# A change to a kernel

A Trainium2 kernel in raw Bass. Each change is traced through the code before it is run; then its result is given, and at the end why.

## The inputs

From the reference program:

~~~python
kernel_name = 'mk_xattn_ffn_d2_seqx_r8_1f17cd'
~~~

The reference program's inputs, by name, type and shape:

~~~text
x: float32 [8, 128, 512]
ctx_4096: float32 [8, 128, 512]
mask_1x1xSxS2_ff0: float32 [1, 1, 128, 128]
L0_xattn_Wq: float32 [512, 512]
L0_xattn_bq: float32 [512]
L0_xattn_Wk: float32 [512, 512]
L0_xattn_bk: float32 [512]
L0_ffn_W: float32 [512, 512]
L0_ffn_b: float32 [512]
L0_ffn_A: float32 [64, 512]
L0_ffn_B: float32 [512, 64]
L0_ffn_gate_w: float32 [4, 512]
L0_ffn_gate_b: float32 [4]
L1_xattn_q_proj_w: float32 [4096, 512]
L1_xattn_k_proj_w: float32 [1024, 512]
L1_xattn_v_proj_w: float32 [1024, 512]
L1_xattn_o_proj_w: float32 [512, 4096]
L1_xattn_q_norm_w: float32 [128]
L1_xattn_k_norm_w: float32 [128]
L1_ffn_gate_w: int32 [512, 1792]
L1_ffn_gate_z: int32 [4, 1792]
L1_ffn_gate_s: float32 [4, 1792]
L1_ffn_up_w: int32 [512, 1792]
L1_ffn_up_z: int32 [4, 1792]
L1_ffn_up_s: float32 [4, 1792]
L1_ffn_down_w: int32 [1792, 512]
L1_ffn_down_z: int32 [14, 512]
L1_ffn_down_s: float32 [14, 512]
~~~

## The kernel

This version passes the check below. Parts that the changes do not touch are left out, as marked.

~~~python
from contextlib import ExitStack
import concourse.bass as bass
from concourse import mybir
F32 = mybir.dt.float32
F32R = mybir.dt.float32r
I32 = mybir.dt.int32
ALU = mybir.AluOpType
ACT = mybir.ActivationFunctionType
AX_X = mybir.AxisListType.X
P = 128
T = 8
HALF = T // 2
D = 512
KT = D // P
TOK = T * P
NKV = 8
REP = 4
RANKS = (8, 16, 32, 64)
# ... lines 19 to 27 left out
WQ0, WKEY, WFFN, WVAL = 12, 16, 24, 28
WGRP = 36
# ... lines 30 to 33 left out
STEPS = NKV * T
DONE = T + STEPS
BODY = 2 * T
def cross_attention_ffn(nc, x, ctx, ctxT, wk0, wq0, bqk, wkey, wffn, wval, agT, bTb, gate_b, norm_w, mask,
                        wqo, ffn_w, ffn_z, ffn_s, out):
    with ExitStack() as stack:
        def sb(name, shape, dt=F32):
            return stack.enter_context(nc.sbuf_tensor(name, shape, dt))
        def sem(name):
            return stack.enter_context(nc.semaphore(name))
        resid = sb("resid", [P, T, D])
        xnT_hi = sb("xnT_hi", [P, KT, TOK], F32R)
        xnT_lo = sb("xnT_lo", [P, KT, TOK], F32R)
        split = sb("split", [P, 4, 2 * KT * D], F32R)
        kv = sb("kv", [P, 2 * T * KT * 2 * P])
        raw = sb("raw", [P, 2, D])
        tb = sb("tb", [P, 2 * D])
        land = sb("land", [P, 2, 2 * D])
        headT = sb("headT", [P, D])
# ... lines 53 to 59 left out
        ident = sb("ident", [P, P])
        mask_sb = sb("mask_sb", [P, P])
        mhalf = sb("mhalf", [P, T])
        eps = sb("eps", [P, T])
        eps_sum = sb("eps_sum", [P, REP])
        bias = sb("bias", [P, 2 * KT])
        nw = sb("nw", [P, 2])
        wqk = sb("wqk", [P, 1])
# ... lines 68 to 75 left out
        ssq = sb("ssq", [P, 2, REP])
        msq = sb("msq", [P, 2, REP])
        rms = sb("rms", [P, 4, REP])
        nmax = sb("nmax", [P, T])
        rsum = sb("rsum", [P, T])
        rinv = sb("rinv", [P, T])
        sc = sb("sc", [P, T, NR])
# ... lines 83 to 88 stand in the diff
            return raw[:, i, :] if i < 2 else land[:, 1, (i - 2) * D:(i - 1) * D]
        QUART = KT * TOK
        q0T = kv[:, 0:QUART].rearrange("p (m n) -> p m n", m=KT)
        k0T = kv[:, QUART:2 * QUART].rearrange("p (m n) -> p m n", m=KT)
        ctxn = kv[:, 2 * QUART:3 * QUART].rearrange("p (b n) -> p b n", b=T)
        xnT32 = kv[:, 3 * QUART:4 * QUART].rearrange("p (m n) -> p m n", m=KT)
        o = 2 * QUART
        hs = kv[:, o:o + T * RMAX].rearrange("p (b n) -> p b n", b=T)
        hmT = kv[0:RMAX + 1, o + T * RMAX:o + T * RMAX + TOK]
# ... lines 98 to 104 stand in the diff
        def unit_raw(par, which):
            a = (2 * par + which) * UW
            return kv[:, a:a + UW]
        def gated(par):
            a = 4 * UW + par * TOK
            return kv[:, a:a + TOK]
        accT = kv[:, 2 * QUART:3 * QUART].rearrange("p (c n) -> p c n", c=KT)
        upped, tmp_a, tmp_b, tmp_c = (kv[:, 3 * QUART + k * TOK:3 * QUART + (k + 1) * TOK] for k in range(4))
        hidden = tb[:]
        def unit_w(par, part):
            return split[:, 1 - par, part * D:(part + 1) * D]
        def unit_h(par, part):
            a = (2 * par + part) * TOK
            return split[:, 2:4, :].rearrange("p b n -> p (b n)")[:, a:a + TOK]
        def wbuf(b, part):
            return split[:, b, part * KT * D:(part + 1) * KT * D].rearrange("p (m n) -> p m n", m=KT)
        def ctxT_half(h, part):
            return wbuf(2 + h, part)
# ... lines 123 to 129 stand in the diff
                k, h = c // 3, c % 3 - 1
                if h < 0:
                    return wbuf(0, part)[:, k, :]
                return ctxT_half(h, part)[:, k, :]
            if c < WKEY:
                return wbuf(1, part)[:, c - WQ0, :]
            if c < WFFN:
                return wbuf((c - WKEY) // KT, part)[:, c % KT, :]
            if c < WVAL:
                return wbuf(0, part)[:, c - WFFN, :]
            if c < WGRP:
                return wbuf(1 - (c - WVAL) // KT, part)[:, c % KT, :]
            g, k = divmod(c - WGRP, 2 * KT)
            return wbuf((WQ_BUF if k < KT else WO_BUF)[g % 2], part)[:, k % KT, :]
        def chunk_raw(c):
            if c < FIRST:
                return kv[:, 3 * QUART + c * D:3 * QUART + (c + 1) * D]
            return raw_slot(c % RING)
        p0T = (headT, prob)
        def as32(ap):
            return ap.bitcast(F32)
        def heads(ap):
            return ap.rearrange("p (h n) -> p h n", h=REP)
        def over(col, n):
            return col.unsqueeze(2).to_broadcast([P, col.shape[1], n])
        def tile(t):
            return slice(t * P, (t + 1) * P)
# ... lines 157 to 166 stand in the diff
            return land[:, c % 2, :].rearrange("p (b s h a) -> p b s h a", b=KT, s=2, h=REP)[:, :, which]
        def by_head(ap):
            return ap.rearrange("p (h b a) -> p b h a", h=REP, b=KT)
        pair = [stack.enter_context(nc.psum_tensor(f"pair{i}", [P, 2 * D], F32)) for i in range(4)]
        bank = [pair[i // 2][:, i % 2 * D:(i % 2 + 1) * D] for i in range(8)]
# ... lines 172 to 178 left out
        s_wqk = sem("wqk_ready")
# ... lines 180 to 192 left out
        s_xlo = sem("ln_lo")
# ... lines 194 to 201 left out
        s_pe0 = sem("probs0_copied")
        s_pv0 = sem("pv0")
        s_at0 = sem("attended0")
        s_ka = sem("key_product")
        s_ks = sem("key_squares")
# ... lines 207 to 214 stand in the diff
        s_one = sem("ones_row")
        s_he = sem("lora_copied")
        s_w = sem("ffn0_product")
        s_add = sem("resid_added")
# ... lines 219 to 226 left out
        s_qt = sem("q_copied")
        s_bw = sem("blocks_written")
        s_br = sem("blocks_landed")
        s_c = sem("scores")
# ... lines 231 to 243 left out
        s_uw = [sem("unit_loaded0"), sem("unit_loaded1")]
# ... lines 245 to 268 left out
        def lo_done(eng, c):
            if isinstance(c, int) and c < WQ0 and c % 3:
                eng.wait_ge(s_loc, c - c // 3)
            elif isinstance(c, int) and c < WQ0:
                eng.wait_ge(s_lo, c // 3 + 1)
            elif isinstance(c, int) and c < WGRP + KT:
                eng.wait_ge(s_lo, c - WQ0 + KT + 1)
            elif isinstance(c, int) and c == WGRP + POOL_EARLY:
                eng.wait_ge(s_lo, WGRP + KT - WQ0 + KT + 1)
            elif isinstance(c, int) and c < WGRP + LATE:
                eng.wait_ge(s_elo, c - WGRP - KT + 1 - (c > WGRP + POOL_EARLY))
            else:
                eng.wait_ge(s_lo, c - WQ0 + KT + 1 - (LATE - KT - 1))
        def at(p, k):
            return k if p is None else BODY * p + k
# ... lines 284 to 293 left out
        LAST = UNITS - 1
# ... lines 295 to 320 left out
        def _(sp):
            def load(c, src):
                if c >= FIRST + RING:
                    lo_done(sp, c - RING)
                sp.dma_start(chunk_raw(c), src).then_inc(s_first[c] if c < FIRST else s_raw[c % RING], 16)
            for k in range(KT):
                load(3 * k, wk0[k])
                for h in range(2):
                    load(3 * k + 1 + h, ctxT[k, :, h * D:(h + 1) * D])
                if k in (1, 2):
                    half = slice(HALF * (k - 1), HALF * k)
                    sp.dma_start(resid[:, half, :], x[half].rearrange("b p d -> p b d")).then_inc(s_x[k - 1], 16)
# ... lines 333 to 348 stand in the diff
                lo_done(sp, WGRP + n - (2 if n >= KT + 2 else KT))
                sp.dma_start(raw[:, n % 2, :], wqo[n]).then_inc(s_wq[n % 2], 16)
            def bounce_columns(c):
                return slice(0 if c < STEPS else P, 2 * P if c >= PLAG else P)
            def bounce_write(c):
                cols = bounce_columns(c)
                if c < STEPS:
                    sp.wait_ge(s_tq, c + 1)
                if c >= PLAG:
                    sp.wait_ge(s_tp, c - PLAG + 1)
                if c >= 2:
                    sp.wait_ge(s_br, 16 * (c - 1))
                for quad in range(KT):
                    rows = slice(32 * quad, 32 * (quad + 1))
                    sp.dma_start(scr[c % 2][:, :, quad, cols].rearrange("d e c -> e d c"),
                                 tb[rows, :].rearrange("e (d c) -> e d c", d=KT)[:, :, cols]).then_inc(s_bw, 16)
            def bounce_read(c):
                cols = bounce_columns(c)
                sp.wait_ge(s_bw, 16 * KT * (c + 1))
                if c >= 2:
                    sp.wait_ge(s_qt, min(c - 1, STEPS))
                if c >= PLAG + 2:
                    sp.wait_ge(s_ptl, c - PLAG - 1)
                sp.dma_start(land[:, c % 2, :].rearrange("p (b c) -> p b c", b=KT)[:, :, cols],
                             scr[c % 2].rearrange("d e b c -> (d e) b c")[:, :, cols]).then_inc(s_br, 16)
# ... lines 374 to 387 left out
            def load_part(i, par, which):
                src = (ffn_w[i], ffn_z[bass.ds(i, 1), :].to_broadcast([P, UW]))[which]
                sp.dma_start(unit_raw(par, which).bitcast(I32), src).then_inc(s_uw[par], 16)
            for j in range(-LEAD, STEPS - 2):
                step(j)
                if j in FIRST_UNITS:
                    par, which = FIRST_UNITS[j]
                    sp.wait_ge(s_c, T * -(-(par + 1) * 2 * UW // TOK))
                    load_part(par, par, which)
            with sp.Fori(0, UNITS // 2 - 1) as p:
                for u in range(2):
                    sp.wait_ge(s_uu, 2 * p + u + 1)
                    sp.wait_ge(s_ud, 2 * p + u + 1)
                    for which in range(2):
                        load_part(2 * p + u + 2, u, which)
            for t in range(T):
                by_pool = sum(k <= t for k in OUT_POOL)
                if t in OUT_POOL:
                    sp.wait_ge(s_po, by_pool)
                else:
                    sp.wait_ge(s_add, DONE + t + 1 - by_pool)
                sp.dma_start(out[t], resid[:, t, :]).then_inc(s_out, 16)
            sp.wait_ge(s_out, 16 * T)
        @block.gpsimd
        def _(pool):
            pool.memset(ident[:], 0.0).then_inc(s_const, 1)
            pool.memset(mhalf[:], -0.5).then_inc(s_const, 1)
# ... lines 415 to 417 left out
            pool.affine_select(out=ident[:], in_=ident[:], compare_op=ALU.not_equal, fill=1.0, base=0,
# ... lines 419 to 424 left out
            def ln_rstd(k, h):
                n = 2 * k + h
                first, end = LN_GROUPS[h] if k == 3 else (HALF * h, HALF * (h + 1))
                cols, size = slice(first, end), end - first
                pool.wait_ge(s_ag, T * k + end)
                pool.tensor_tensor(veps[:, cols], mv[:, cols, 1], eps[:, 0:size], ALU.add).then_inc(s_ve, 1)
                pool.wait_ge(s_ve, n + 1)
                pool.tensor_tensor(rstd[:, cols], veps[:, cols], mhalf[:, 0:size], ALU.pow).then_inc(s_rstd, 1)
            def rms_of(par, n, s_in, s_mid, s_done):
# ... lines 434 to 440 stand in the diff
            lo(3 * 2)
            lo(3 * 3)
            ln_rstd(0, 1)
            for c in range(WQ0, WFFN):
                lo(c)
            for m in range(2 * T):
                rms_of(m % 2, m + 1, s_ks, s_km, s_kr)
                if m in (1, 3):
                    ln_rstd(1, m // 2)
                if T + 1 <= m < T + 1 + KT:
                    lo(WFFN + m - (T + 1))
            for c in range(WVAL, WVAL + 2 * KT):
# ... lines 453 to 455 left out
            for c in range(WGRP, WGRP + KT):
                lo(c)
            def sub(i, p, cols, done):
                n, par = unit_at(p, i), i % 2
                turn = n // 2 if p is None else p + i // 2
                zero = unit_raw(par, 1)[:, cols].bitcast(I32)
                pool.wait_ge(s_uw[par], 32 * (turn + 1))
                pool.tensor_tensor(zero, unit_raw(par, 0)[:, cols].bitcast(I32), zero, ALU.subtract).then_inc(done, 1)
# ... lines 464 to 469 left out
            def hidden_lo(i, p):
                n, par = unit_at(p, i), i % 2
                pool.wait_ge(s_hh, n + 1)
                pool.tensor_tensor(unit_h(par, 1), hidden, as32(unit_h(par, 0)), ALU.subtract).then_inc(s_hl, 1)
# ... lines 474 to 493 left out
            def weight_lo(n, p):
                pool.wait_ge(s_wh, at(p, n) - KT + 1)
                pool.tensor_tensor(chunk_dst(WGRP + n, 1), raw[:, n % 2, :], as32(chunk_dst(WGRP + n, 0)),
                                   ALU.subtract).then_inc(s_lo, 1)
            def step(j, p):
                def valid(k):
                    return 0 <= k and (p is not None or k < STEPS)
                if valid(j + 3):
                    i = j + 3
                    pool.wait_ge(s_ri, at(p, i) + 1)
                    pool.tensor_tensor(heads(prob[:]), heads(prob[:]), over(rinv[:, 0:REP], P), ALU.mult)\
                        .then_inc(s_pn, 1)
                if valid(j + LEAD - 1):
# ... lines 507 to 509 left out
                    pool.tensor_tensor(msq[:, i % 2, :], ssq[:, i % 2, :], eps_sum[:], ALU.add).then_inc(s_ms, 1)
# ... lines 511 to 513 left out
                    pool.tensor_tensor(rms[:, i % 4, :], msq[:, i % 2, :], mhalf[:, 0:REP], ALU.pow).then_inc(s_rr, 1)
# ... lines 515 to 577 left out
        def _(act):
            def hi(c):
# ... lines 580 to 584 left out
                act.activation(chunk_dst(c, 0), chunk_raw(c), ACT.Copy).then_inc(s_hi, 1)
            def ln_hi(k, t, keep=False):
# ... lines 587 to 589 left out
                if keep:
                    act.activation(xnT32[:, :, tile(t)], src, ACT.Copy)
                act.activation(xnT_hi[:, :, tile(t)], src, ACT.Copy).then_inc(s_xhi, 1)
            for c in range(WQ0):
# ... lines 594 to 596 left out
            hi(WQ0)
            act.wait_ge(s_small, 80)
            for n in range(4 * KT):
# ... lines 600 to 607 left out
                if 1 <= n < KT:
                    hi(WQ0 + n)
                if 2 * KT <= n < 3 * KT:
                    hi(WKEY + n - 2 * KT)
            for c in range(WKEY + KT, WFFN):
                hi(c)
            p0 = norm[:].rearrange("p a n -> p (a n)")
            for b in range(T):
                act.wait_ge(s_nm0, b // HALF + 1)
                act.activation(p0[:, tile(b)], bank[4 + b // HALF][:, tile(b % HALF)], ACT.Exp,
                               bias=nmax[:, b:b + 1], scale=SCALE0, accum_out=rsum[:, b:b + 1]).then_inc(s_ex0, 1)
            for h in range(2):
                act.wait_ge(s_pt0, HALF * (h + 1))
                act.activation(p0T[h][:], bank[h][:], ACT.Copy).then_inc(s_pe0, 1)
            def squares(src, par, s_done):
                for h in range(REP):
# ... lines 624 to 646 stand in the diff
                if c == WVAL:
                    act.wait_ge(s_ka, 2 * T)
                hi(c)
            for h in range(2):
                act.wait_ge(s_ht, HALF * (h + 1))
                act.activation(hmT[0:RMAX, h * D:(h + 1) * D], bank[4 + h][0:RMAX, :], ACT.Copy).then_inc(s_he, 1)
            act.wait_ge(s_w, T)
            for c in range(WVAL + KT, WGRP):
                hi(c)
            def copy_values(m):
                act.wait_ge(s_v, m + 1)
                vb, t = divmod(m, T)
                act.activation(val[:, t * NKV * P + vb * D:t * NKV * P + (vb + 1) * D], bank[6 + m % 2][:],
                               ACT.Copy).then_inc(s_ve1, 1)
            for m in range(T + 3):
# ... lines 662 to 664 left out
                for c in ((WGRP, WGRP + 1, WGRP + 2), (WGRP + 3,))[m - T + 1] if T - 1 <= m <= T else ():
                    hi(c)
            def weight_hi(n, p):
                turn = (n - KT) // 2 + 1 if p is None else BODY // 2 * p + (n - KT) // 2 + 1
# ... lines 669 to 676 left out
                act.activation(chunk_dst(WGRP + n, 0), raw[:, n % 2, :], ACT.Copy).then_inc(s_wh, 1)
            def step(j, p):
                def valid(k):
                    return 0 <= k and (p is not None or k < STEPS)
                if valid(j):
# ... lines 682 to 684 left out
                    act.activation(aoT_hi[:], bank[6][:], ACT.Copy).then_inc(s_ah, 1)
                if valid(j + LEAD - 1):
# ... lines 687 to 692 left out
                    for h in range(REP):
# ... lines 694 to 700 left out
                if p is not None or 0 <= j < STEPS - 10:
                    weight_hi(10 + j, p)
                if valid(j + LEAD - 1):
                    i = j + LEAD - 1
# ... lines 705 to 711 stand in the diff
                    if i >= 1 or p is not None:
                        act.wait_ge(s_e, at(p, i))
                    act.activation(vcur_hi[:], val[:, bass.ds(g * P + (i % T) * NKV * P, P)], ACT.Copy)\
                        .then_inc(s_vh, 1)
# ... lines 716 to 718 left out
                if valid(j + 2):
# ... lines 720 to 723 left out
                    act.activation(by_head(probT_hi[:]), landed(i + PLAG, 1), ACT.Copy).then_inc(s_pt, 1)
                if valid(j + 4):
# ... lines 726 to 729 left out
                    for h in range(REP):
# ... lines 731 to 733 left out
            def ready(i, p, cols, part, done):
                act.activation(unit_w(i % 2, part), unit_raw(i % 2, 1)[:, cols].bitcast(I32), ACT.Copy).then_inc(done, 1)
# ... lines 736 to 754 left out
            with act.Fori(0, STEPS // BODY - 1) as p:
                for j in range(WARM, WARM + BODY):
                    step(j, p)
            for j in range(STEPS - BODY + WARM, STEPS):
# ... lines 759 to 779 left out
            def first(h, which):
# ... lines 781 to 783 left out
                for k in range(2):
                    act.wait_ge(s_it, 2 * KT * h + KT * which + k + 1)
                    act.activation((dst, tmp)[k][:, half(h)], bank[src[k]][:], ACT.Copy,
                                   scale=gu_s[:, 0, KT * which + k:KT * which + k + 1]).then_inc(s_ta, 1)
            def silu(i, p, cols=slice(0, TOK)):
                act.activation(gated(i % 2)[:, cols], gated(i % 2)[:, cols], ACT.Silu).then_inc(s_si, 1)
            def take(i, p, pos, dst, scale):
                act.wait_ge(s_it, item(unit_at(p, i), pos))
                act.activation(dst, pair[pos % 4][:], ACT.Copy, scale=scale).then_inc(s_ta, 1)
            def hidden_hi(i, p):
                n, par = unit_at(p, i), i % 2
                act.wait_ge(s_hm, n + 2)
                act.activation(unit_h(par, 0), hidden, ACT.Copy).then_inc(s_hh, 1)
            def unit(i, p):
                n, par = unit_at(p, i), i % 2
# ... lines 799 to 851 left out
            def last_hi(h):
                act.wait_ge(s_hm, UNITS + 1 + h)
                act.activation(unit_h(LAST % 2, 0)[:, half(h)], hidden[:, half(h)], ACT.Copy).then_inc(s_hh, 1)
# ... lines 855 to 859 left out
            act.activation(tmp_b, pair[13 % 4][:], ACT.Copy, scale=down_s[:, 1 - LAST % 2, 3:4]).then_inc(s_ta, 1)
            act.wait_ge(s_ds, UNITS)
            for e, (h, c) in enumerate(((0, 0), (0, 3), (1, 0))):
# ... lines 863 to 865 left out
                act.activation((tmp_a if c == 0 else tmp_c)[:, half(h)], bank[last_bank(c, h)][:], ACT.Copy,
                               scale=down_s[:, LAST % 2, c:c + 1]).then_inc(s_ta, 1)
            for e, t in enumerate(OUT_POOL):
                act.wait_ge(s_ot, t + 1)
                act.activation(out_tmp(e), bank[out_bank(t)][:], ACT.Copy).then_inc(s_oc, 1)
        @block.vector
        def _(dve):
            def ln_tile_stats(t):
                dve.bn_stats(st[:, t, :], resid[:, t, :]).then_inc(s_st, 1)
            def ln_stats(k, h, first=None, end=None, done=0):
                first, end = HALF * h if first is None else first, HALF * (h + 1) if end is None else end
                for t in range(first + done, end):
                    ln_tile_stats(t)
                ln_aggr(k, first, end)
            def ln_aggr(k, first, end):
                for t in range(first, end):
                    dve.wait_ge(s_st, T * k + t + 1)
                    dve.bn_aggr(mv[:, t, :], st[:, t, :]).then_inc(s_ag, 1)
            def ln_norm(k, t):
                n = T * k + t
                group = [h for h, (first, _) in enumerate(LN_GROUPS) if t >= first][-1] if k == 3 else t // HALF
# ... lines 887 to 889 left out
                dve.tensor_scalar(ln_buf(k, t), resid[:, t, :], mv[:, t, 0:1], rstd[:, t:t + 1],
                                  ALU.subtract, ALU.mult).then_inc(s_xn, 1)
            def ln_lo(k, t):
                n = T * k + t
                dve.wait_ge(s_xhi, n + 1)
                dve.tensor_tensor(xnT_lo[:, :, tile(t)], ln_bank(k, t)[:].rearrange("p (m n) -> p m n", m=KT),
                                  as32(xnT_hi[:, :, tile(t)]), ALU.subtract).then_inc(s_xlo, 1)
# ... lines 897 to 910 left out
            dve.tensor_tensor(wqk[:], nw[:, 0:1], nw[:, 1:2], ALU.mult).then_inc(s_wqk, 1)
# ... lines 912 to 915 left out
            for h in range(2):
                cols = slice(HALF * h, HALF * (h + 1))
                dve.wait_ge(s_sc0, HALF * (h + 1))
                dve.tensor_reduce(rinv[:, cols], heads(bank[4 + h][:]), AX_X, ALU.max).then_inc(s_mx0, 1)
                dve.wait_ge(s_mx0, h + 1)
                dve.tensor_scalar(nmax[:, cols], rinv[:, cols], -SCALE0, None, ALU.mult).then_inc(s_nm0, 1)
            dve.wait_ge(s_nm0, 2)
            for h in range(2):
                cols = slice(HALF * h, HALF * (h + 1))
                dve.wait_ge(s_ex0, HALF * (h + 1))
# ... lines 926 to 940 stand in the diff
                                         in1=resid[:, b, :], op0=ALU.mult, op1=ALU.add).then_inc(s_at0, 1)
            for m in range(2, 2 * T + 1):
# ... lines 943 to 952 stand in the diff
                if m == 4:
                    ln_stats(1, 1, done=2)
                if m == 6:
# ... lines 956 to 958 left out
            for h in range(2):
                cols = slice(HALF * h, HALF * (h + 1))
                src = bank[6 + h][:, 0:HALF * (RMAX + NR)].rearrange("p (b n) -> p b n", b=HALF)
                dve.wait_ge(s_h, HALF * (h + 1))
                dve.tensor_copy(hs[:, cols, :], src[:, :, 0:RMAX])
                dve.tensor_tensor(sc[:, cols, :], src[:, :, RMAX:RMAX + NR],
# ... lines 965 to 974 left out
            for r in range(1, NR):
                rows = slice(RANKS[r - 1], RANKS[r])
                dve.tensor_tensor(hs[:, :, rows], hs[:, :, rows],
                                  ind[:, :, r - 1:r].to_broadcast([P, T, RANKS[r] - RANKS[r - 1]]), ALU.mult)\
# ... lines 979 to 993 left out
            def early_lo(n):
                dve.wait_ge(s_wh, n - KT + 1)
                dve.tensor_tensor(chunk_dst(WGRP + n, 1), raw[:, n % 2, :], as32(chunk_dst(WGRP + n, 0)),
                                  ALU.subtract).then_inc(s_elo, 1)
            def step(j, p):
                def valid(k):
                    return 0 <= k and (p is not None or k < STEPS)
                if valid(j + 3):
# ... lines 1002 to 1004 left out
                    dve.reciprocal(rinv[:, 0:REP], rsum[:, 0:REP]).then_inc(s_ri, 1)
# ... lines 1006 to 1010 left out
                if valid(j + 3):
# ... lines 1012 to 1014 left out
                    dve.transpose(blocks_of(1), split32(prob[:])).then_inc(s_tp, 1)
                if valid(j + LEAD):
# ... lines 1017 to 1020 left out
                    dve.transpose(blocks_of(0), split32(bank[i % 2][:])).then_inc(s_tq, 1)
                if valid(j + 4):
                    i = j + 4
                    n = at(p, i)
                    dve.wait_ge(s_c, n + 1)
                    dve.wait_ge(s_rr, n + 1)
                    for h in range(REP):
                        cur = bank[2 + i % 2][:, tile(h)]
# ... lines 1029 to 1064 left out
            def take(i, p, pos, dst, scale, acc, in_place=False):
                cur = pair[pos % 4][:]
# ... lines 1067 to 1070 left out
            def take_down(i, p, pos, c, first):
                n = unit_at(p, i)
                owner = n - (1 if pos > 4 else 2)
                scale = down_s[:, (i - (1 if pos > 4 else 2)) % 2, c:c + 1]
                dve.wait_ge(s_ds, owner + 1)
                if first:
                    dve.wait_ge(s_it, item(n, pos))
                    dve.tensor_scalar(accT[:, c, :], pair[pos % 4][:], scale, None, ALU.mult).then_inc(s_tv, 1)
                else:
                    take(i, p, pos, accT[:, c, :], scale, accT[:, c, :])
            def times_silu(i, cols, src, done):
                dve.tensor_tensor(hidden[:, cols], src, gated(i % 2)[:, cols], ALU.mult).then_inc(s_hm, 1)
            def unit(i, p):
                n, par = unit_at(p, i), i % 2
                g = gated(par)
                def scale(k):
# ... lines 1087 to 1111 left out
            def first_take(h, k, src, dst, in_place=False):
                which = 0 if dst is not upped else 1
                dve.wait_ge(s_it, 2 * KT * h + KT * which + k + 1)
                cur = bank[src][:]
# ... lines 1116 to 1129 left out
            g0 = gated(0)
# ... lines 1131 to 1150 left out
            def last_sum(h):
                cur = bank[2 * (10 % 4) + h][:]
# ... lines 1153 to 1155 left out
                dve.scalar_tensor_tensor(out=cur, in0=cur, scalar=gu_s[:, LAST % 2, 2 * KT - 1:2 * KT],
                                         in1=upped[:, half(h)], op0=ALU.mult, op1=ALU.add).then_inc(s_u3, 1)
# ... lines 1158 to 1170 left out
            dve.scalar_tensor_tensor(out=accT[:, 2, :], in0=pair[12 % 4][:], scalar=down_s[:, 1 - LAST % 2, 2:3],
                                     in1=accT[:, 2, :], op0=ALU.mult, op1=ALU.add).then_inc(s_tv, 1)
            dve.wait_ge(s_ds, UNITS)
            for h, c in ((0, 1), (0, 2), (1, 3), (1, 1), (1, 2)):
# ... lines 1175 to 1179 left out
                dve.scalar_tensor_tensor(out=dst, in0=bank[last_bank(c, h)][:], scalar=down_s[:, LAST % 2, c:c + 1],
                                         in1=dst, op0=ALU.mult, op1=ALU.add).then_inc(s_tv, 1)
# ... lines 1182 to 1187 left out
        def _(pe):
            def three(dst, l_hi, l_lo, r_hi, r_lo, first, last):
                pe.matmul(dst, l_hi, r_hi, start=first, stop=False)
                pe.matmul(dst, l_hi, r_lo, start=False, stop=False)
                return pe.matmul(dst, l_lo, r_hi, start=False, stop=last)
            def ln_transpose(k, t):
# ... lines 1194 to 1199 left out
                elif k == 3 and t >= HALF:
                    pe.wait_ge(s_xlo, n - 3)
                elif n >= 2 and not (k == 3 and t < HALF):
                    pe.wait_ge(s_xlo, n - 1)
                for m in range(KT):
                    done = pe.transpose(ln_bank(k, t)[:, tile(m)], ln_buf(k, t)[:, tile(m)], ident[:])
                done.then_inc(s_xt, 1)
            pe.wait_ge(s_const, 5)
            def kq0(n, k):
# ... lines 1209 to 1212 left out
                done = three(bank[KQ_BANK[n % 6]][:], wbuf(is_q, 0)[:, k, tile(m)], wbuf(is_q, 1)[:, k, tile(m)],
# ... lines 1214 to 1216 left out
            for k in range(KT):
                lo_done(pe, 3 * k)
                lo_done(pe, 3 * k + 1)
                for n in (0, 2, 4, 1, 3, 5) if k == 0 else range(6):
                    if n == 1:
                        lo_done(pe, 3 * k + 2)
# ... lines 1223 to 1227 left out
            for n in range(6, 4 * KT):
                if n == 2 * KT:
                    lo_done(pe, WKEY - 1)
                    pe.wait_ge(s_xlo, T)
# ... lines 1232 to 1238 left out
                    done = pe.matmul(bank[4 + b // HALF][:, tile(b % HALF)], q0T[:, m, tile(b)], k0T[:, m, tile(b)],
                                     start=(m == 0), stop=(m == KT - 1))
                done.then_inc(s_sc0, 1)
            def keys(m):
# ... lines 1243 to 1252 stand in the diff
            p0 = norm[:].rearrange("p a n -> p (a n)")
            for b in range(T):
                pe.wait_ge(s_ex0, b + 1)
                pe.transpose(bank[b // HALF][:, tile(b % HALF)], p0[:, tile(b)], ident[:]).then_inc(s_pt0, 1)
            keys(1)
# ... lines 1258 to 1263 stand in the diff
                          start=True, stop=True).then_inc(s_pv0, 1)
            def dense(t):
# ... lines 1266 to 1291 stand in the diff
                    c = (t % HALF) * (RMAX + NR)
                    done = pe.matmul(bank[6 + t // HALF][:, c:c + RMAX + NR], xnT32[:, k, tile(t)], ag_sb[:, k, :],
                                     start=(k == 0), stop=(k == KT - 1))
# ... lines 1295 to 1301 stand in the diff
            for t in range(T):
                pe.transpose(bank[4 + t // HALF][0:RMAX, tile(t % HALF)], hs[:, t, :], ident[:]).then_inc(s_ht, 1)
            pe.wait_ge(s_he, 1)
            pe.wait_ge(s_one, 1)
# ... lines 1306 to 1308 left out
            for t in range(HALF, T):
                pe.wait_ge(s_add, t - HALF + 1)
                dense(t)
                routed(t)
            def values(m):
                vb, t = divmod(m, T)
                if t == 0:
                    lo_done(pe, WVAL + KT * (vb + 1) - 1)
                if m >= 2:
                    pe.wait_ge(s_ve1, m - 1)
                for k in range(KT):
                    done = three(bank[6 + m % 2][:], ctxT_tile(t, 0, k), ctxT_tile(t, 1, k),
# ... lines 1321 to 1330 left out
            def first(h, which, k, b):
                product(bank[b][:], unit_w(0, which)[:, tile(k)], xnT_hi[:, k, half(h)], xnT_lo[:, k, half(h)])\
                    .then_inc(s_it, 1)
            def both(i, p, q, kind, k):
                par = i % 2
                for h in range(2):
                    if kind in "GU":
                        w, r_hi, r_lo = unit_w(par, 0 if kind == "G" else 1), xnT_hi[:, k, half(h)], xnT_lo[:, k, half(h)]
                    else:
                        w, r_hi, r_lo = unit_w(par, 2), unit_h(par, 0)[:, half(h)], unit_h(par, 1)[:, half(h)]
# ... lines 1341 to 1349 left out
            def unit(i, p):
                n = unit_at(p, i)
                for pos, (kind, k) in enumerate(ORDER):
# ... lines 1353 to 1375 left out
                    if kind == "D" and k == 0:
                        pe.wait_ge(s_ud, n)
                        pe.wait_ge(s_hl, n)
                    both(i - {"G": 0, "U": 0, "D": 1, "E": 2}[kind], p, pos % 4, kind, k)
            def step(j, p):
# ... lines 1381 to 1384 left out
                if valid(j + LEAD):
                    i = j + LEAD
                    n, t = at(p, i), i % T
                    if t == 0:
                        lo_done(pe, WGRP + n + KT - 1)
                    if i == T and p is None:
                        lo_done(pe, WGRP + LATE - 1)
                    if i < T and p is None:
                        pe.wait_ge(s_xlo, 2 * T + t + 1)
# ... lines 1394 to 1397 left out
                    for k in range(KT):
                        done = three(bank[i % 2][:], xnT_hi[:, k, tile(t)], xnT_lo[:, k, tile(t)],
                                     wbuf(b, 0)[:, k, :], wbuf(b, 1)[:, k, :], k == 0, k == KT - 1)
                    done.then_inc(s_a, 1)
                for m in VALUES_AT.get(j, ()) if p is None and j < -2 else ():
                    values(m)
# ... lines 1404 to 1416 stand in the diff
                    n = at(p, i)
                    if i == 0 and p is None:
                        pe.wait_ge(s_ve1, 2 * T - 1)
                    pe.wait_ge(s_ptl, n + 1)
# ... lines 1421 to 1423 left out
                    three(bank[6][:], vcur_hi[:], vcur_lo[:], probT_hi[:], probT_lo[:], True, True)\
# ... lines 1425 to 1430 left out
                if valid(j):
                    n, t = at(p, j), j % T
                    if t == 0:
                        lo_done(pe, WGRP + n + 2 * KT - 1)
# ... lines 1435 to 1439 left out
                    for h in range(REP):
                        done = three(bank[7][:], aoT_hi[:, tile(h)], aoT_lo[:, tile(h)],
                                     wbuf(b, 0)[:, h, :], wbuf(b, 1)[:, h, :], h == 0, h == REP - 1)
# ... lines 1443 to 1446 left out
                if p is None and j == STEPS - 2:
                    pe.wait_ge(s_ex, STEPS)
                    pe.wait_ge(s_ug, 1)
                    pe.wait_ge(s_xlo, 3 * T + HALF)
                    for k in range(KT):
                        first(0, 0, k, k)
            for j in range(-LEAD, WARM):
                step(j, None)
            with pe.Fori(0, STEPS // BODY - 1) as p:
                for j in range(WARM, WARM + BODY):
                    step(j, p)
            for j in range(STEPS - BODY + WARM, STEPS):
# ... lines 1459 to 1462 left out
            first(0, 1, 0, 6)
            ln_transpose(3, T - 2)
            for k in range(1, 3):
                pe.wait_ge(s_xlo, 3 * T + HALF + k)
                first(0, 1, k, 3 + k)
            ln_transpose(3, T - 1)
            pe.wait_ge(s_ta, 3)
            first(0, 1, 3, 6)
            pe.wait_ge(s_xlo, 4 * T)
            for k, b in enumerate((1, 2, 3, 7)):
# ... lines 1473 to 1476 left out
                first(1, 0, k, b)
            for k, b in enumerate((0, 4, 5, 6)):
# ... lines 1479 to 1484 left out
                first(1, 1, k, b)
# ... lines 1486 to 1510 left out
            for t in range(T):
# ... lines 1512 to 1516 left out
                for c in range(KT):
                    done = pe.transpose(bank[out_bank(t)][:, tile(c)], accT[:, c, tile(t)], ident[:])
                done.then_inc(s_ot, 1)
def _program(nc, shapes):
    args = {n: nc.dram_tensor(f"in_{n}_dram", s, d, kind="ExternalInput").ap() for n, s, d in shapes}
    args["out"] = nc.dram_tensor("out_0_dram", (T, P, D), F32, kind="ExternalOutput").ap()
    cross_attention_ffn(nc, **args)
def kernel(**inputs):
# ... lines 1525 to 1528 left out
    def rows(w):
        return w.T
    def blocks(w, n):
        return w.reshape(-1, P, w.shape[1] // n, n).transpose(2, 0, 1, 3)
    def units(w):
        return w.reshape(KT, P, UNITS, P).transpose(2, 1, 0, 3).reshape(UNITS, P, D)
    def unit_rows(w):
        return w.reshape(KT, UNITS, P).transpose(1, 0, 2).reshape(UNITS, D)
    laid = {
        "x": a["x"],
        "ctx": a["ctx_4096"],
        "ctxT": a["ctx_4096"].reshape(TOK, D).T.reshape(KT, P, TOK),
# ... lines 1541 to 1547 stand in the diff
            .reshape(KT, P, RMAX + NR).transpose(1, 0, 2),
        "bTb": np.concatenate([rows(a["L0_ffn_B"]), a["L0_ffn_b"][None]], 0),
        "gate_b": a["L0_ffn_gate_b"][None],
        "norm_w": np.stack([a["L1_xattn_q_norm_w"], a["L1_xattn_k_norm_w"]], 1),
        "mask": a["mask_1x1xSxS2_ff0"][0, 0],
        "wqo": np.concatenate([blocks(rows(a["L1_xattn_q_proj_w"]), D),
                               rows(a["L1_xattn_o_proj_w"]).reshape(NKV, REP, P, D)], 1).reshape(-1, P, D),
        "ffn_w": np.concatenate([units(a["L1_ffn_gate_w"]), units(a["L1_ffn_up_w"]),
                                 a["L1_ffn_down_w"].reshape(UNITS, P, D)], 2),
        "ffn_z": np.concatenate([unit_rows(a["L1_ffn_gate_z"]), unit_rows(a["L1_ffn_up_z"]),
                                 a["L1_ffn_down_z"]], 1),
        "ffn_s": np.concatenate([a["L1_ffn_gate_s"].reshape(KT, UNITS, P).transpose(2, 1, 0),
                                 a["L1_ffn_up_s"].reshape(KT, UNITS, P).transpose(2, 1, 0),
                                 a["L1_ffn_down_s"].reshape(UNITS, KT, P).transpose(2, 0, 1)], 2),
# ... lines 1562 to 1567 left out
~~~

## The check

Each version is built for the chip and then run in the instruction-level simulator with its race detector on. The run must end, and the outputs must be finite and agree with the reference within bounds. A version can fail by a data race, a semaphore race, a deadlock, NaN or inf, wrong values, a read of memory that it has not written, or a refusal by the build. The simulator fills memory that was never written with NaN and refuses most reads of bytes that still belong to an earlier tile.

## Change 1, to the kernel above

~~~diff
--- before.py
+++ after.py
@@ -83,6 +83,7 @@
         pmax = sb("pmax", [P, T, NR])
         ind = sb("ind", [P, T, NR - 1])
         scr = nc.dram_tensor("block_bounce", (2, KT, 32, KT, 2 * P), F32, kind="Internal").ap()
+        key_scr = nc.dram_tensor("key_bounce", (4, KT, 32, KT, P), F32, kind="Internal").ap()
         norm = tb[:].rearrange("p (a n) -> p a n", a=2)
         score, sq = land[:, 0, 0:D], land[:, 0, D:2 * D]
         def raw_slot(i):
@@ -98,7 +99,13 @@
         o += T * RMAX + TOK
         btb_sb = kv[0:RMAX + 1, o:o + D]
         ag_sb = kv[:, o + D:o + D + KT * (RMAX + NR)].rearrange("p (m n) -> p m n", m=KT)
-        keyT = kv[:, 0:2 * QUART]
+        def key_tile(m):
+            return kv[:, m * D:(m + 1) * D]
+        def key_columns(g, t):
+            u, h = g % 2, g // 2
+            return key_tile(u * T + t).rearrange("p (b c) -> p b c", b=KT)[:, :, h * 32:(h + 1) * 32]
+        def key_columns_at(p, u, h, t):
+            return key_tile(u * T + t).rearrange("p (b c) -> p b c", b=KT)[:, :, bass.ds(p * 32 + h * 32, 32)]
         val = kv[:, 2 * QUART:4 * QUART]
         UW = 3 * D
         GATE, UP, DOWN = (slice(k * D, (k + 1) * D) for k in range(3))
@@ -123,7 +130,8 @@
         def ctxT_tile(t, part, k):
             return ctxT_half(t // HALF, part)[:, k, (t % HALF) * P:(t % HALF + 1) * P]
         KQ_BANK = (0, 1, 2, 3, 6, 7)
-        PV_BANK = (2, 3, 4, 5)
+        PV_BANK = (2, 3, 0, 1)
+        KEY_BANK = (6, 7, 4, 5)
         WQ_BUF, WO_BUF = (1, 0), (2, 3)
         def chunk_dst(c, part):
             if c < WQ0:
@@ -157,10 +165,14 @@
         def ln_buf(k, t):
             return kv[:, 2 * QUART + t * D:2 * QUART + (t + 1) * D] if k == 3 else (headT, score)[t % 2][:]
         def ln_bank(k, t):
-            return bank[(4, 5, 0, 1, 4, 5, 7, 0)[t] if k == 3 else 4 + t % 2]
+            return bank[(4, 5, 0, 1, 4, 5, 7, 0)[t] if k == 3 else (2 if k == 1 else 4) + t % 2]
         LN_GROUPS = ((0, HALF), (HALF, HALF + 2), (HALF + 2, T - 1), (T - 1, T))
         def split32(ap):
             return ap.rearrange("p (h d e) -> p d h e", h=REP, d=KT)
+        def turned(m):
+            return tb[:, m % 2 * D:(m % 2 + 1) * D]
+        def by_block(ap):
+            return ap.rearrange("p (d h a) -> p d h a", d=KT, h=REP)
         def blocks_of(which):
             return tb[:].rearrange("p (d s h a) -> p d s h a", d=KT, s=2, h=REP)[:, :, which]
         def landed(c, which):
@@ -207,8 +219,9 @@
         s_km = sem("key_meansq")
         s_kr = sem("key_rms")
         s_kn = sem("key_normed")
-        s_kt = sem("key_transposed")
-        s_ke = sem("key_copied")
+        s_kt = sem("key_blocks_turned")
+        s_kw = [sem("key_blocks_written0"), sem("key_blocks_written1")]
+        s_kl = [sem("key_landed0"), sem("key_landed1")]
         s_h = sem("lora_down_product")
         s_rt = sem("routing_chain")
         s_ht = sem("lora_transposed")
@@ -333,16 +346,41 @@
             for dst, src in ((bias, bqk), (nw, norm_w), (mask_sb, mask), (gb, gate_b.to_broadcast([P, NR])),
                              (gds, ffn_s)):
                 sp.dma_start(dst[:], src).then_inc(s_small, 16)
-            for c in range(WQ0, WGRP):
-                w, c0 = [(w, c0) for w, c0 in ((wq0, WQ0), (wkey, WKEY), (wffn, WFFN), (wval, WVAL))
-                         if c >= c0][-1]
-                load(c, w[c - c0])
+            def weights(first, end):
+                for c in range(first, end):
+                    w, c0 = [(w, c0) for w, c0 in ((wq0, WQ0), (wkey, WKEY), (wffn, WFFN), (wval, WVAL))
+                             if c >= c0][-1]
+                    load(c, w[c - c0])
+            for c in range(WQ0, WFFN + KT):
+                weights(c, c + 1)
                 if c == WKEY - 1:
                     sp.dma_start(ctxn, ctx.rearrange("b p d -> p b d")).then_inc(s_ctxn, 16)
                 if c == WFFN - 1:
                     sp.wait_ge(s_pv0, T)
                     sp.dma_start(ag_sb, agT).then_inc(s_lora, 16)
                     sp.dma_start(btb_sb, bTb).then_inc(s_lora, 16)
+            def key_write(m):
+                sp.wait_ge(s_kt, m + 1)
+                if m >= 4:
+                    sp.wait_ge(s_kl[m % 2], 16 * (m // 2 - 1))
+                for quad in range(KT):
+                    sp.dma_start(key_scr[m % 4][:, :, quad, :].rearrange("d e c -> e d c"),
+                                 turned(m)[32 * quad:32 * (quad + 1), :].rearrange("e (d c) -> e d c", d=KT))\
+                        .then_inc(s_kw[m % 2], 16)
+            def key_read(m):
+                sp.wait_ge(s_kw[m % 2], 16 * KT * (m // 2 + 1))
+                sp.dma_start(key_tile(m), key_scr[m % 4].rearrange("d e b c -> (d e) (b c)"))\
+                    .then_inc(s_kl[m % 2], 16)
+            key_write(0)
+            key_write(1)
+            key_read(0)
+            for m in range(3, 2 * T + 2):
+                if m <= 2 * T:
+                    key_write(m - 1)
+                key_read(m - 2)
+                if T + 4 <= m < T + 4 + KT:
+                    weights(WVAL + m - T - 4, WVAL + m - T - 3)
+            weights(WVAL + KT, WGRP)
             for k in range(KT):
                 load(WGRP + k, wqo[k])
             def group_chunk(n):
@@ -434,7 +472,7 @@
                 pool.wait_ge(s_in, n)
                 pool.tensor_tensor(msq[:, par, :], ssq[:, par, :], eps[:, 0:REP], ALU.add).then_inc(s_mid, 1)
                 pool.wait_ge(s_mid, n)
-                pool.tensor_tensor(rms[:, par, :], msq[:, par, :], mhalf[:, 0:REP], ALU.pow).then_inc(s_done, 1)
+                pool.tensor_tensor(rms[:, (n - 1) % 4, :], msq[:, par, :], mhalf[:, 0:REP], ALU.pow).then_inc(s_done, 1)
             for k in range(2):
                 lo(3 * k)
             ln_rstd(0, 0)
@@ -624,23 +662,15 @@
                     done = act.activation(sq[:, tile(h)], src[:, tile(h)], ACT.Square, scale=float(P) ** -0.5,
                                           accum_out=ssq[:, par, h:h + 1])
                 done.then_inc(s_done, 1)
-            act.wait_ge(s_wqk, 1)
-            for m in range(2 * T + 2):
-                if m < 2 * T:
-                    act.wait_ge(s_ka, m + 1)
-                    if m >= 2:
-                        act.wait_ge(s_kr, m - 1)
-                    if m >= 1:
-                        act.wait_ge(s_ks, m)
-                    squares(bank[6 + m % 2], m % 2, s_ks)
+            for m in range(2 * T):
+                act.wait_ge(s_ka, m + 1)
+                if m >= 2:
+                    act.wait_ge(s_kr, m - 1)
+                if m >= 1:
+                    act.wait_ge(s_ks, m)
+                squares(bank[KEY_BANK[m % 4]], m % 2, s_ks)
                 if 5 <= m < 5 + T:
                     ln_hi(1, m - 5, keep=True)
-                if m >= 2:
-                    n = m - 2
-                    act.wait_ge(s_kt, n + 1)
-                    g0 = REP * (n // T)
-                    act.activation(keyT.rearrange("p (g n) -> p g n", g=NKV)[:, g0:g0 + REP, tile(n % T)],
-                                   heads(bank[2 + n % 2][:]), ACT.Copy, scale=wqk[:, 0:1]).then_inc(s_ke, 1)
                 if T + 1 <= m < T + 1 + KT:
                     hi(WFFN + m - (T + 1))
             for c in range(WVAL, WVAL + KT):
@@ -705,7 +735,9 @@
                     act.wait_ge(s_br, 16 * (at(p, i) + 1))
                     if p is not None or i >= 1:
                         act.wait_ge(s_c, at(p, i))
-                    act.activation(by_head(headT[:]), landed(i, 0), ACT.Copy).then_inc(s_qt, 1)
+                    if i == 0 and p is None:
+                        act.wait_ge(s_wqk, 1)
+                    act.activation(by_head(headT[:]), landed(i, 0), ACT.Copy, scale=wqk[:, 0:1]).then_inc(s_qt, 1)
                 if valid(j + 2):
                     i = j + 2
                     g = i // T if p is None else 2 * p + i // T
@@ -926,15 +958,20 @@
                 dve.reciprocal(rinv[:, cols], rsum[:, cols]).then_inc(s_ri0, 1)
             def key_norm(n):
                 dve.wait_ge(s_kr, n + 1)
+                cur = heads(bank[KEY_BANK[n % 4]][:])
+                dve.tensor_tensor(cur, cur, over(rms[:, n % 4, :], P), ALU.mult).then_inc(s_kn, 1)
+            def key_turn(n):
+                dve.wait_ge(s_kn, n + 1)
                 if n == 0:
                     dve.wait_ge(s_pt0, T)
                 if n >= 2:
-                    dve.wait_ge(s_kt, n - 1)
-                dve.tensor_tensor(heads(norm[:, n % 2, :]), heads(bank[6 + n % 2][:]), over(rms[:, n % 2, :], P),
-                                  ALU.mult).then_inc(s_kn, 1)
+                    dve.wait_ge(s_kw[n % 2], 16 * KT * (n // 2))
+                dve.transpose(by_block(turned(n)), split32(bank[KEY_BANK[n % 4]][:])).then_inc(s_kt, 1)
             for b in range(T):
                 if b % HALF == 0:
                     key_norm(b // HALF)
+                if b % HALF == 2:
+                    key_turn(b // HALF)
                 dve.wait_ge(s_ri0, b // HALF + 1)
                 dve.wait_ge(s_pv0, b + 1)
                 dve.scalar_tensor_tensor(out=resid[:, b, :], in0=bank[PV_BANK[b % 4]][:], scalar=rinv[:, b:b + 1],
@@ -943,10 +980,12 @@
                 if m == 2:
                     dve.wait_ge(s_at0, T)
                     ln_stats(1, 0)
+                if m >= 3:
+                    key_norm(m - 1)
                 if 3 <= m < 3 + T:
                     ln_norm(1, m - 3)
                 if m >= 3:
-                    key_norm(m - 1)
+                    key_turn(m - 1)
                 if m == 3:
                     ln_tile_stats(HALF)
                     ln_tile_stats(HALF + 1)
@@ -1243,10 +1282,10 @@
                 kb, t = divmod(m, T)
                 if t == 0:
                     lo_done(pe, WKEY + KT * (kb + 1) - 1)
-                if m >= 2:
-                    pe.wait_ge(s_kn, m - 1)
+                if m >= len(KEY_BANK):
+                    pe.wait_ge(s_kt, m - len(KEY_BANK) + 1)
                 for k in range(KT):
-                    done = three(bank[6 + m % 2][:], ctxT_tile(t, 0, k), ctxT_tile(t, 1, k),
+                    done = three(bank[KEY_BANK[m % 4]][:], ctxT_tile(t, 0, k), ctxT_tile(t, 1, k),
                                  wbuf(kb, 0)[:, k, :], wbuf(kb, 1)[:, k, :], k == 0, k == KT - 1)
                 done.then_inc(s_ka, 1)
             keys(0)
@@ -1258,6 +1297,8 @@
             pe.wait_ge(s_ctxn, 16)
             for b in range(T):
                 pe.wait_ge(s_pe0, b // HALF + 1)
+                if b == 3:
+                    pe.wait_ge(s_pe0, 2)
                 if b >= 4:
                     pe.wait_ge(s_at0, b - 3)
                 pe.matmul(bank[PV_BANK[b % 4]][:], p0T[b // HALF][:, tile(b % HALF)], ctxn[:, b, :],
@@ -1266,26 +1307,17 @@
                 for k in range(KT):
                     three(bank[t % 4][:], xnT_hi[:, k, tile(t)], xnT_lo[:, k, tile(t)],
                           wbuf(0, 0)[:, k, :], wbuf(0, 1)[:, k, :], k == 0, False)
-            for m in range(2, 2 * T + 2):
-                if m < 2 * T:
-                    keys(m)
-                else:
-                    if m == 2 * T:
-                        lo_done(pe, WVAL - 1)
-                    dense(m - 2 * T)
+            for m in range(2, 2 * T):
+                keys(m)
                 if 4 <= m < 4 + T:
                     ln_transpose(1, m - 4)
-                if m >= 2:
-                    n = m - 2
-                    if n == 0:
-                        pe.wait_ge(s_at0, T)
-                    pe.wait_ge(s_kn, n + 1)
-                    if n >= 2:
-                        pe.wait_ge(s_ke, n - 1)
-                    for h in range(REP):
-                        done = pe.transpose(bank[2 + n % 2][:, tile(h)], norm[:, n % 2, tile(h)], ident[:])
-                    done.then_inc(s_kt, 1)
+            lo_done(pe, WVAL - 1)
+            pe.wait_ge(s_at0, T)
+            for t in range(2):
+                pe.wait_ge(s_xlo, T + t + 1)
+                dense(t)
             pe.wait_ge(s_lora, 32)
+            pe.wait_ge(s_kt, 2 * T)
             pe.wait_ge(s_xlo, 2 * T)
             for t in range(T):
                 for k in range(KT):
@@ -1295,7 +1327,6 @@
                 done.then_inc(s_h, 1)
             def routed(t):
                 pe.matmul(bank[t % 4][:], hmT[:, tile(t)], btb_sb, start=False, stop=True).then_inc(s_w, 1)
-            pe.wait_ge(s_ke, 2 * T)
             for t in range(2, HALF):
                 dense(t)
             pe.wait_ge(s_rt, 3 + NR + NR - 1)
@@ -1404,13 +1435,16 @@
                 if valid(j + 4):
                     i = j + 4
                     n, t = at(p, i), i % T
-                    g = i // T if p is None else 2 * p + i // T
+                    if i == 0 and p is None:
+                        for par in range(2):
+                            pe.wait_ge(s_kl[par], 16 * T)
+                    g = i // T
+                    cols = key_columns(g, t) if p is None else key_columns_at(p, g % 2, g // 2, t)
                     pe.wait_ge(s_qt, n + 1)
                     if p is not None or i >= 2:
                         pe.wait_ge(s_ex, n - 1)
                     for h in range(REP):
-                        done = pe.matmul(bank[2 + i % 2][:, tile(h)], headT[:, tile(h)],
-                                         keyT[:, bass.ds(g * TOK + t * P, P)], start=True, stop=True)
+                        done = pe.matmul(bank[2 + i % 2][:, tile(h)], headT[:, tile(h)], cols, start=True, stop=True)
                     done.then_inc(s_c, 1)
                 def attend():
                     i = j + 1
@@ -1541,7 +1575,8 @@
         "wk0": rows(a["L0_xattn_Wk"]).reshape(KT, P, D),
         "wq0": rows(a["L0_xattn_Wq"]).reshape(KT, P, D),
         "bqk": np.concatenate([a["L0_xattn_bq"].reshape(KT, P).T, a["L0_xattn_bk"].reshape(KT, P).T], 1),
-        "wkey": blocks(rows(a["L1_xattn_k_proj_w"]), D).reshape(2 * KT, P, D),
+        "wkey": blocks(rows(a["L1_xattn_k_proj_w"]).reshape(D, REP, 2, P).transpose(0, 2, 1, 3).reshape(D, 2 * D), D)
+            .reshape(2 * KT, P, D),
         "wffn": rows(a["L0_ffn_W"]).reshape(KT, P, D),
         "wval": blocks(rows(a["L1_xattn_v_proj_w"]), D).reshape(2 * KT, P, D),
         "agT": rows(np.concatenate([a["L0_ffn_A"], a["L0_ffn_gate_w"]], 0))
~~~

### Trace

1. The hunks in order.
- `key_scr`: a DRAM bounce of four slots.
- `keyT` becomes `key_tile`, `key_columns`, `key_columns_at`, over `kv[0:8192]`.
- `PV_BANK` becomes (2,3,0,1); `KEY_BANK` (6,7,4,5) is new.
- `ln_bank` for k=1 moves to banks 2/3. `turned` and `by_block` are views of `tb`.
- Semaphores: `s_ke` goes, `s_kt` is renamed, `s_kw[2]` and `s_kl[2]` come.
- SP: `weights`, `key_write`, `key_read`, and a new order of loads.
- Pool: the rms slot becomes (n-1)%4.
- ACT: the key copy is removed, and `wqk` scales `headT` instead.
- DVE: `key_norm` works in place in PSUM; `key_turn` is added.
- PE: keys over four banks, a PV wait, dense reordered, score operand `cols`.
- Host: `wkey` heads are permuted.

2. Is the layout right? `split32` reads a bank as [token, d, h, e]. The 32x32 transpose gives `turned[32q+e, (d,h,a)]` = key of token 32q+a, head h, dim 32d+e. `key_write` puts this at `key_scr[d,e,q,(h a)]`. `key_read` gives partition (d e), free (q, h a). `key_columns` takes columns h*32 to h*32+32 of each q, so it yields [dim, 4, 32] in token order. The host's `reshape(D, REP, 2, P).transpose(0,2,1,3)` puts head g = 2r+u in block u at place r, which matches `u, h = g % 2, g // 2`. In the loop, n//T = 2p + i//T, so u = (i//T)%2 and h = p + (i//T)//2; the offset `p*32 + h*32` agrees. 128 columns feed a 128-column output.

3. Is the norm weight still applied once? The partition of `headT` is the head dim, so `scale=wqk[:, 0:1]` multiplies the same product as before. The first use waits `s_wqk` 1, and ACT runs in order afterwards. This closes.

4. PSUM. PV b=2 writes bank 0 after `s_pe0` 1; b=3 writes bank 1 after the added `s_pe0` 2; b=4 reuses bank 2 after `s_at0` 1. keys(2) writes bank 4, whose exp readers finished before the p0 transposes waited `s_ex0`. keys(4) reuses bank 6 after `s_kt` 1, the end of turn(0); keys(15) waits `s_kt` 12, the turn of 11, in bank 5. ln transposes for k=1 in banks 2/3 take data from `ln_norm`, issued after `s_at0` T. Dense 0 and 1 use banks 0 and 1 after `s_at0` T. The LoRA products in 6/7 wait `s_kt` 16. No conflict is visible.

5. The rms slots: Pool at m writes slot m%4. Its input needs keys(m), which needs turn(m-4), issued on DVE after waiting `s_kn` for norm(m-4). The old reader has therefore finished.

6. `tb` as `turned`: turn(0) waits `s_pt0` T, so p0 is dead. turn(2) waits `s_kw[0]` 64, which is write(0). Could write(2) fill that count? It needs `s_kt` 3, which turn(2) itself raises, so the wait is exact. Writes 14 and 15 are waited for by reads 14 and 15 before SP issues the WGRP loads that the later step transposes depend on.

7. `kv[0:8192]`: read(0) follows `s_kt` 1, which follows `s_pt0` T and so all score products of layer 0. The old q0T and k0T are dead. Scores wait `s_kl[par]` 16*T = 128 on each parity, which is all eight reads of each. That total is exact.

8. Deadlock? SP takes write(0), write(1), read(0), then for m=3: write(2), read(1); m=4: write(3), read(2); m=5: write(4), read(3). turn(n) needs write(n-2), which comes earlier on SP. WVAL loads begin at m=12, after write(11), and need the lo of WFFN chunks, which Pool makes from m=9 on; keys(9) needs only `s_kt` 6. No cycle shows.

9. `s_kw` for reads: when read(m) waits 64*(m//2+1), SP has issued writes up to m+1. The last of the same parity is m, so every increment on that semaphore is needed. Exact.

10. `s_kl` for writes. write(4) waits `s_kl[0]` >= 16*(4//2-1) = 16, meant as read(0), the last reader of slot 0. By step 8, read(2) was issued at m=4, before write(4) at m=5, and it also increments `s_kl[0]` by 16. Does anything make read(0) finish before read(2) is issued? read(2) waits only `s_kw[0]` 128, the writes 0 and 2. write(2) waits `s_kt` 3; write(3) waits `s_kt` 4. No engine waits on `s_kl` before write(4). So reads 0 and 2 can both be in flight, and 16 can be reached with any mixture of their increments.

11. Would one SP queue order them? The Trainium skill's DMA page says completion is not FIFO per issuing engine, and warns that two DMAs in flight on one semaphore can meet a wait before the earlier has landed. The case repeats: write(5) waits `s_kl[1]` 16 with reads 1 and 3 issued; write(10) waits 64 (reads 0,2,4,6) with read(8) also issued; write(15) waits 96 (reads 1 to 11) with read(13) issued.

12. Does another wait rescue it? write(m-1) waits on the other parity; the turns wait on `s_kw`, which the writes raise. In the older code `s_raw` has one semaphore per ring slot and `s_x` one per half, so counts there are kept apart even on one queue. Nothing printed closes step 10. The consequence would be write(4) overwriting `key_scr[0]` while read(0) still reads it.

13. Weighing. Layout, banks, `tb`, `kv` and queue progress hold on the printed lines. The unsafe place is `sp.wait_ge(s_kl[m % 2], 16 * (m // 2 - 1))`, first met at write(4): two parities for a four-slot ring leave two reads on one counter. A semaphore race is forecast; the DRAM overlap is its consequence. The remaining doubt is whether the detector takes same-queue DMAs as ordered.

Verdict before the run: it fails with a semaphore race (chance of passing: 30 in 100).

### Result

The version failed with a data race.

~~~text
RaceCondition: Single-core race (core 0)
WRITE(kv) without proper synchronization with prior op READ(kv) which is PE instruction #1901, but this WRITE is only synchronized with PE instructions through #1897. The current op is SDMA packets on HWDGE queue of SP (qSPDynamicHW) engines 0,1,2,3,4,5,6,7,8,9,10,11,12,13,14,15 (#352 on engine 0).
Prior Instruction I-7215 :  PE Matmult out=[dt.float32@pair1_set+384:[[1024, 128], [1, 128]]] in=[dt.float32@kv_set:R[PE_tmp_7210][[16384, 128], [128, 4], [1, 32]], dt.float32@headT_set+384:[[512, 128], [1, 128]]] start_tensor_calc=True stop_tensor_calc=True tile_size=(128, 128) tile_position=(0, 0)  update:S[scores]++1
Current Instruction I-723 :  SP DMACopy wait:S[scores]>=24 out=[dt.int32@kv_set:[[16384, 128], [1, 1536]]] in=[dt.int32@in_ffn_w_dram_set:[[1536, 128], [1, 1536]]] queue=qSPDynamicHW mode=Copy oob_is_err=True cce_op=AluOpType.bypass single_packet=False ant_dge_precooked=True  update:S[unit_loaded0]+=16
~~~

## Trying a fix

The current instruction is SP's load of `ffn_w[0]` into `kv` columns 0 to 1535, behind `S[scores]>=24`. The prior one is a PE score matmul (h = 3) still reading `kv`. The old `keyT` kept head g at `g * TOK`, so 24 scores freed 3072 columns. `key_columns` now keeps heads 0, 2, 4, 6 striped through tiles 0 to 7 and heads 1, 3, 5, 7 through tiles 8 to 15. Tile m is last read by score 48 + m, so 49 + m scores free it. The four 1536-column parts cover three tiles each: they need 51, 54, 57 and 60, not 24, 24, 48 and 48. A larger count at an early step of `FIRST_UNITS` could stop SP before it feeds those scores, so the loads also move, to steps 47, 50, 53 and 56. `gated(0)` likely stays safe behind `s_ex` STEPS.

~~~diff
--- before.py
+++ after.py
@@ -429,8 +429,8 @@
             for j in range(-LEAD, STEPS - 2):
                 step(j)
-                if j in FIRST_UNITS:
-                    par, which = FIRST_UNITS[j]
-                    sp.wait_ge(s_c, T * -(-(par + 1) * 2 * UW // TOK))
-                    load_part(par, par, which)
+                part, off = divmod(j - (STEPS - 2 * T - 1), UW // D)
+                if off == 0 and 0 <= part < 4:
+                    sp.wait_ge(s_c, STEPS - 2 * T + (part + 1) * (UW // D))
+                    load_part(part // 2, part // 2, part % 2)
             with sp.Fori(0, UNITS // 2 - 1) as p:
                 for u in range(2):
~~~

Each part now waits for the last score on its three tiles: 51, 54, 57, 60. PE gives these at steps 46, 49, 52 and 55, one step before SP reaches the load, so SP should not stop its own feed. The totals on `s_uw` stay 32 per unit. The risk is a deadlock: Pool's left-out early `sub` calls may wait for unit 1 before the steps that scores 57 to 60 need. Unit 0 is likely only used after the loop. Chance of passing: 68 in 100.

The patched version passed the check.

The pass confirms that waits of 51, 54, 57 and 60 close the race and that SP still feeds the scores; the patched version was not run on a chip. It cures the fault: each wait counts a part's last reader. It gives up earlier starts for the unit loads. The contents of `FIRST_UNITS` are left out, so its need to go is a guess; the new steps and the new counts were not run apart.

## Why change 1 failed

A region may be overwritten only after its last reader, and a count of scores stands for that reader only under the layout it was computed for. This rule comes from the code. Before the change, each head's own 1024 columns made the count in the `s_c` wait right. By the code a chip would be harmed: nothing holds the load behind the later reads, so keys can be overwritten.

The trace in hindsight. Step 7 stopped short, though what it states holds. It asked who used `kv[0:8192]` before the keys and when they land; it never asked who writes there next. The false statement on this fault is in step 13, that `kv` holds on the printed lines. No step visited `unit_raw` or `load_part`, whose wait the diff leaves unchanged. Step 2 had already derived that tiles u*T to u*T + 7 serve the heads of one parity. Setting that beside `T * -(-(par + 1) * 2 * UW // TOK)` would have shown the load released too early.

Steps 10 to 13 forecast a semaphore race on `s_kl`. The patched version keeps those lines unchanged, two parities for a four-slot ring, and passes, so as the forecast of this check it was wrong. Step 10's conclusion, that reads 0 and 2 can both be in flight, is false, and so are the cases like it in step 11, step 12's "Nothing printed closes step 10" and step 13's unsafe place. `key_write` moves 32 rows and `key_read` 128, so by the Trainium skill's DMA page each runs on all 16 engines, and each engine's increment lands only after every earlier write of that engine. SP issues read(0) before write(2), and read(2) waits `s_kw[0]` 128, which needs write(2)'s increment from every engine. So read(0) has landed before read(2) is issued, and read(m-2) before read(m) in the same way. Increments that are ordered after the counted ones do no harm to the wait. This was not run on a chip.

To carry over. When a change re-lays a buffer so that a region's last reader may be another one, recompute every wait that frees the region for its next writer, including waits the diff does not touch.
